# A change to a kernel

A Trainium2 kernel in raw Bass. Each change is traced through the code before it is run; then its result is given, and at the end why.

## The inputs

From the reference program:

~~~python
kernel_name = 'mk_gnn_preln_d1_gnn_r8_7c8c53'
_drawn_inputs = setup_inputs
def setup_inputs(seed: int=0):
    np.random.seed(seed)
    _w = jnp.asarray
    def _rec_inputs():
        import jax
        import jax.numpy as jnp
        _gk = jax.random.key(seed)
        x = -0.0005121 + 1.001 * jax.random.normal(jax.random.fold_in(_gk, 1), (6250, 64), jnp.float32)
        src = jax.random.randint(jax.random.fold_in(_gk, 2), (200000,), 0, 6250, jnp.int32)
        dst = jnp.minimum((6250 * jax.random.uniform(jax.random.fold_in(_gk, 3), (200000,)) ** 2.0).astype(jnp.int32), 49999)
        _o = jnp.argsort(dst, stable=True)
        src = src[_o]
        dst = dst[_o]
        edge_attr_64 = 0.000189758 + 1.00013 * jax.random.normal(jax.random.fold_in(_gk, 12), (200000, 64), jnp.float32)
        return (x, src, dst, edge_attr_64)
    x, src, dst, edge_attr_64 = _rec_inputs()
    def _L0_gnn_setup():
        import jax, jax.numpy as jnp
        import numpy as np
        N_NODES = 6250
        N_EDGES = 100000
        D_NODE = 64
        HID = 64
        N_TGT = 64
        def _init_linear(key, fan_in, fan_out):
            kw, kb = jax.random.split(key)
            bound = 1.0 / np.sqrt(fan_in)
            W = jax.random.uniform(kw, (fan_in, fan_out), minval=-bound, maxval=bound, dtype=jnp.float32)
            b = jax.random.uniform(kb, (fan_out,), minval=-bound, maxval=bound, dtype=jnp.float32)
            return (W, b)
        key = jax.random.key(seed)
        ks = jax.random.split(key, 8)
        x = jax.random.normal(ks[0], (N_NODES, D_NODE), dtype=jnp.float32)
        edge_index = jax.random.randint(ks[1], (2, N_EDGES), 0, N_NODES, dtype=jnp.int64)
        edge_attr = jax.random.normal(ks[2], (N_EDGES, HID), dtype=jnp.float32)
        u = jax.random.normal(ks[3], (1, 16), dtype=jnp.float32)
        batch = jnp.zeros((N_NODES,), dtype=jnp.int64)
        W1a, b1a = _init_linear(ks[4], D_NODE + HID, HID)
        W1b, b1b = _init_linear(ks[5], HID, HID)
        W2a, b2a = _init_linear(ks[6], D_NODE + HID, HID)
        W2b, b2b = _init_linear(ks[7], HID, N_TGT)
        return {'x': x, 'edge_index': edge_index, 'edge_attr': edge_attr, 'u': u, 'batch': batch, 'W1a': W1a, 'b1a': b1a, 'W1b': W1b, 'b1b': b1b, 'W2a': W2a, 'b2a': b2a, 'W2b': W2b, 'b2b': b2b}
    _L0_gnn_all = _L0_gnn_setup()
    _L0_gnn_in = {k: v for k, v in _L0_gnn_all.items() if k in ('u', 'W1a', 'b1a', 'W1b', 'b1b', 'W2a', 'b2a', 'W2b', 'b2b')}
    del _L0_gnn_all
    return {'x': x, 'src': src, 'dst': dst, 'edge_attr_64': edge_attr_64, 'L0_gnn_u': _L0_gnn_in['u'], 'L0_gnn_W1a': _L0_gnn_in['W1a'], 'L0_gnn_b1a': _L0_gnn_in['b1a'], 'L0_gnn_W1b': _L0_gnn_in['W1b'], 'L0_gnn_b1b': _L0_gnn_in['b1b'], 'L0_gnn_W2a': _L0_gnn_in['W2a'], 'L0_gnn_b2a': _L0_gnn_in['b2a'], 'L0_gnn_W2b': _L0_gnn_in['W2b'], 'L0_gnn_b2b': _L0_gnn_in['b2b']}
def setup_inputs(seed=0):
    import zlib
    import numpy as np
    out = dict(_drawn_inputs(seed))
    spreads = {}
    factors = {'edge_attr_64': 8.0,
     'L0_gnn_W1a': 6.748,
     'L0_gnn_b1a': 8.0,
     'L0_gnn_W1b': 2.915,
     'L0_gnn_b1b': 5.064,
     'L0_gnn_b2a': 5.473}
    for name, (base, spread) in spreads.items():
        noise = np.random.default_rng([zlib.crc32(name.encode()), seed]).standard_normal(out[name].shape)
        drawn = base * np.exp(spread * noise) if base else spread * noise
        out[name] = jnp.asarray(drawn.astype(out[name].dtype))
    for name, factor in factors.items():
        out[name] = (out[name] * factor).astype(out[name].dtype)
    return out
~~~

## The kernel

This version passes the check below. Parts that the changes do not touch are left out, as marked.

~~~python
import concourse.bass as bass
from concourse import mybir
from contextlib import ExitStack
N_NODES, D, N_EDGES = 6250, 64, 200000
P = 128
S, DN = 0, 1
SIDES = 2
SUB = 4
TILES = (6, SIDES * SUB)
GE = tuple(P * n for n in TILES)
NPG = 4
MACRO = 5
MACROS = 23
DENSE = MACROS * MACRO
SPARSE = -(-(N_EDGES - DENSE * GE[DN]) // GE[S])
DT = DENSE * TILES[DN]
COLS = DT + SPARSE * TILES[S]
# ... lines 18 to 21 left out
BUCKETS = 10
UNITS = 5
PLACES = P // SIDES
BLOCKS = BUCKETS // SIDES
PER = BUCKETS // MACRO
NT = BUCKETS * UNITS
REAL = NT * P
NTURNS = -(-NT // NPG)
NTP = NTURNS * NPG
# ... lines 31 to 33 left out
W = D + 1
# ... lines 35 to 50 left out
EARLY_CONSTS = 16
POWER_STEP = 1 << 23
FIRST_POWER = (127 + 60) * POWER_STEP
SHIFT = 1.5 * 2.0 ** 23
# ... lines 55 to 84 left out
PAIRS = NPG // 2
HALF = PAIRS * P
# ... lines 87 to 91 left out
def done(n):
    return n + START
# ... lines 94 to 97 left out
class Count:
    def __init__(self, base, per=0, turn=None):
        self.base, self.per, self.turn = base, per, turn
    def plus(self, k):
        return Count(self.base + k, self.per, self.turn)
    def times(self, k, more=0):
        return self.base * k + more if self.turn is None else self.turn * (self.per * k) + (self.base * k + more)
    def value(self, more=0):
        return self.times(1, more)
    def mod(self, n):
        assert self.per % n == 0
        return self.base % n
    def div(self, n):
        assert self.per % n == 0
        return Count(self.base // n, self.per // n, self.turn)
# ... lines 113 to 117 left out
def gnn_kernel(nc, x, e_t, e_rows, src_col, dst_col, src_row, dst_row, weights, row_biases, out):
# ... lines 119 to 122 left out
    with ExitStack() as ctx:
# ... lines 124 to 129 left out
        def sems(names):
            return [sem(name) for name in names.split()]
# ... lines 132 to 150 left out
        ones = sb("ones", [P, P])
# ... lines 152 to 155 left out
        ht = sb("ht", [P, NTURNS * HALF])
# ... lines 157 to 162 left out
        dense = sb("dense", [P, NTP * W])
# ... lines 164 to 166 left out
        area = sb("area", [P, AREA])
# ... lines 168 to 186 left out
        iota_i = words(at + DT, DT).bitcast(i32)
        bucket_b = words(at + 2 * DT, DT // 2).bitcast(bf16)
        iota_f = words(at + 2 * DT + DT // 2, DT)
        bias_once = words(at + 3 * DT + DT // 2, 2 * D)
# ... lines 191 to 199 left out
        lane, column = (oh1[:].rearrange("p k c -> p (k c)").bitcast(f32)[:, k * DT:(k + 1) * DT] for k in range(2))
        assert DT >= LOCAL
        place = rank[:, DT:2 * DT]
# ... lines 203 to 232 left out
        srcf = sb("srcf", [P, COLS])
# ... lines 234 to 273 left out
        x_pick = sb("x_pick", [P, SPILL])
        x_idx = sb("x_idx", [P, SPILL], i32)
        z_ps = [pb(f"z_ps{b}", [P, 512]) for b in range(2)]
# ... lines 277 to 283 stand in the diff
            return r3[kind][:, at:at + TILES[kind], :]
        def halves(kind, g):
            return rows3(kind, g).bitcast(bf16)[:, :, 1::2]
# ... lines 287 to 289 left out
        w_in, rowb_in, src_in, dst_in, dsrc_in, base_in = sems("w_in rowb_in src_in dst_in dsrc_in base_in")
        ids_out, bases_out, ptab_out, res_out = sems("ids_out bases_out ptab_out res_out")
        et_in, wp_in, ids_in = ([[sem(f"{n}_{k}{s}") for s in range(r)] for k, r in zip("sd", RING)] for n in ("et", "wp", "ids"))
        gathered = {at: sem(f"gathered{k}") for k, at in enumerate(NEAR)}
        x_rows_in, x_near_in = sems("x_rows_in x_near_in")
        scattered = [sem(f"scattered{k}") for k in range(TABLES)]
        zeros_ready, consts_ready, ones_ready, ident_b_ready = sems("zeros_ready consts_ready ones_ready ident_b_ready")
        row_ready = [sem(f"row_ready{r}") for r in range(2)]
        src_ready, bases_ready, wides_ready, fits_raw, flag_ready = sems("src_ready bases_ready wides_ready fits_raw flag_ready")
        wc_raw, wc_ready, dve_step = sems("wc_raw wc_ready dve_step")
        turns_ready, key_ready, spilled_ready = sems("turns_ready key_ready spilled_ready")
        spill_ranked, slot_hot_ready, spill_listed, x_edge_ready = sems("spill_ranked slot_hot_ready spill_listed x_edge_ready")
        x_diag_ready, x_turned, x_et_ready, x_keys_raw, x_same_ready, x_z_ready, x_relu_ready, x_parts_ready = sems(
            "x_diag_ready x_turned x_et_ready x_keys_raw x_same_ready x_z_ready x_relu_ready x_parts_ready")
        x_raw, x_out_ready, x_idx_ready, x_consts = sems("x_raw x_out_ready x_idx_ready x_consts")
        masks_ready, ranks_raw, ranks_kept, zero_windows = sems("masks_ready ranks_raw ranks_kept zero_windows")
        pool_past, pe_past, sp_past = sems("pool_past pe_past sp_past")
        sum_ready, xc_ready, sq_ready, var_ready = sems("sum_ready xc_ready sq_ready var_ready")
# ... lines 308 to 314 stand in the diff
        slots_ready, routing, routed_ready, local_ready, nodes_ready, summing, summed = sems(
            "slots_ready routing routed_ready local_ready nodes_ready summing summed")
        dparts_ready = sem("dparts_ready")
        table_done, early_in, half_in, early_added = sems("table_done early_in half_in early_added")
        gidx_ready = sems("gidx_ready_s gidx_ready_d")
        dsum_ready, dpick_ready, dsidx_ready, dense_ended, sums_done = sems(
            "dsum_ready dpick_ready dsidx_ready dense_ended sums_done")
        tables_in, pool_part, pool_sum, added, xb_ready, pads_ready = sems("tables_in pool_part pool_sum added xb_ready pads_ready")
        counts_ready, inverse_ready, a_ready, at_raw, at_ready = sems("counts_ready inverse_ready a_ready at_raw at_ready")
        met_ready, met_raw, base_ready = sems("met_ready met_raw base_ready")
        hid_raw, hsum_ready, hid_ready, res_raw, res_ready = sems("hid_raw hsum_ready hid_ready res_raw res_ready")
# ... lines 326 to 331 left out
        def column_of(kind, g, k=0):
            return g.base * TILES[kind] + k + (0 if kind == DN else DT)
        def window_of(kind, g, k=0):
            return g.base * ROWG + k + (0 if kind == DN else 1)
        def ids_of(kind, g):
            first = g.base * ROWE + (0 if kind == DN else GE[DN])
# ... lines 338 to 343 stand in the diff
                    if 0 <= t + lead < NTURNS:
                        stage((t + lead) % 2, t + lead)
        with nc.Block() as block:
            @block.sync
            def _(sp):
                x_rows = x.rearrange("(p t) d -> p t d", t=NT)
                for k, (m, n) in enumerate(X_PARTS):
                    a, b = cols(m, n)
                    sp.dma_start(xs[:, a:b, :], x_rows[:, a:b, :]).then_inc(x_in[k], 16)
                    if k == 1:
                        sp.dma_start(wts[:], weights).then_inc(w_in, 16)
                        sp.dma_start(rowb[:].rearrange("p b d -> p (b d)"), row_biases.to_broadcast([P, 2 * D])
# ... lines 356 to 364 left out
                sp.dma_start(basew[:], first_rows.to_broadcast([P, ROWP * ROWG])).then_inc(base_in, 16)
# ... lines 366 to 381 left out
                def load_windows(kind, g, bases_of):
                    slot = g.mod(RING[kind])
                    for side, base in enumerate(bases_of):
                        sp.dma_start(wp[kind][0:3 * WIN, slot, side, :], pieces[bass.ds(base, 3 * WIN), :]).then_inc(wp_in[kind][slot], 16)
# ... lines 386 to 434 left out
                sp.dma_start(early_tab, sums[TABLES - 1][0:REAL, :].rearrange("(p t) w -> p (t w)", t=NT)).then_inc(early_in, 16)
                sp.wait_ge(summing, done(BUCKETS * (DENSE - MACRO)))
                sp.dma_start(tab[2][:, 0:NT * W], sums[2][0:REAL, :].rearrange("(p t) w -> p (t w)", t=NT)).then_inc(half_in, 16)
                sp.wait_ge(sums_done, 1)
                sp.wait_ge(summed, done(PER * DENSE))
                sp.wait_ge(slots_ready, done(DENSE))
# ... lines 441 to 463 left out
            def _(pool):
                nc.gpsimd.memset(ident[:], 0.0).then_inc(consts_ready, 1)
                nc.gpsimd.iota(power_i[:], pattern=[[0, 1]], base=FIRST_POWER, channel_multiplier=-POWER_STEP).then_inc(consts_ready, 1)
                nc.gpsimd.iota(trash_i[:], pattern=[[0, 1]], base=TRASH, channel_multiplier=1).then_inc(consts_ready, 1)
                nc.gpsimd.iota(wlane_i[:], pattern=[[0, 1]], base=0, channel_multiplier=1).then_inc(consts_ready, 1)
                nc.gpsimd.iota(turn_i, pattern=[[TURN_P, TURNS]], base=0, channel_multiplier=1).then_inc(consts_ready, 1)
                nc.gpsimd.iota(order_i, pattern=[[0, 2], [1, P]], base=0, channel_multiplier=0).then_inc(consts_ready, 1)
                nc.gpsimd.iota(iota_i, pattern=[[1, DT]], base=1, channel_multiplier=0).then_inc(consts_ready, 1)
                nc.gpsimd.memset(xs[:, NT:NTP, :], 0.0).then_inc(consts_ready, 1)
                pool.wait_ge(consts_ready, 8)
                nc.gpsimd.tensor_copy(turn, turn_i).then_inc(consts_ready, 1)
                nc.gpsimd.tensor_copy(order, order_i).then_inc(consts_ready, 1)
                nc.gpsimd.affine_select(out=ident[:], in_=ident[:], compare_op=ALU.not_equal, fill=1.0, base=0,
                                        pattern=[[-1, P]], channel_multiplier=1).then_inc(consts_ready, 1)
                nc.gpsimd.tensor_scalar(limit[:], power_i[:].bitcast(f32), 2.5, None, ALU.mult).then_inc(consts_ready, 1)
                nc.gpsimd.tensor_copy(trash[:], trash_i[:]).then_inc(consts_ready, 1)
                nc.gpsimd.tensor_scalar(wlane[:], wlane_i[:], 1.0 / 3, -1.0 / 3, ALU.mult, ALU.add).then_inc(consts_ready, 1)
                nc.gpsimd.tensor_copy(wlane_f[:], wlane_i[:]).then_inc(consts_ready, 1)
                nc.gpsimd.tensor_copy(iota[:], iota_i[:, 0:LOCAL]).then_inc(consts_ready, 1)
                pool.wait_ge(consts_ready, 16)
                nc.gpsimd.tensor_scalar(untrash[:], trash[:], -1.0, None, ALU.mult).then_inc(consts_ready, 1)
                nc.gpsimd.tensor_scalar(wlane[:], wlane[:], SHIFT, SHIFT, ALU.add, ALU.subtract).then_inc(consts_ready, 1)
                def zero(k):
# ... lines 487 to 507 stand in the diff
                pool.wait_ge(zeros_ready, 1)
                for k in range(TABLES):
                    zero(k)
                pool.sem_inc(low_ready, START)
                def of_turn(m, c):
                    return parts[:, bass.ds(m * NPG, NPG), c, :]
                def low(b, m):
# ... lines 515 to 520 stand in the diff
                        out=sums[t][:, :], out_offset=bass.IndirectOffsetOnAxis(ap=index, axis=0),
                        in_=rows, in_offset=None, compute_op=ALU.add,
                    ).then_inc(scattered[t], 16)
                def table_of(tile):
# ... lines 525 to 570 left out
                pool.wait_ge(flag_ready, 1)
# ... lines 572 to 586 left out
                with pool.Else():
# ... lines 588 to 592 left out
                    def fetch(kind, g):
# ... lines 594 to 596 left out
                        if kind == DN:
                            pool.wait_ge(slots_ready, done(g.value()))
                            pool.dma_start(dsrc, ids[0:1, ids_of(DN, g)].to_broadcast([P, GE[DN]])).then_inc(dsrc_in, 16)
# ... lines 600 to 628 left out
                    for t in range(ANY_TABLES):
                        pool.wait_ge(scattered[t], 16 * (1 + landed(SPARSE, DENSE)))
                    for t in range(ANY_TABLES, TABLES):
                        pool.wait_ge(scattered[t], 16)
                    pool.wait_ge(gathered[DN, 0], 16 * TILES[DN] * DENSE)
                    pool.wait_ge(dsrc_in, 16 * DENSE)
# ... lines 635 to 640 left out
                for m in range(NTURNS):
                    part = bass.ds(m * (NPG * W), NPG * W)
# ... lines 643 to 646 left out
            @block.scalar
            def _(act):
                for s in (sq_ready, std_ready, ht_kept, high_ready, mid_ready, *split_ready, rows_ready, routed_ready, met_ready, at_ready,
                          hid_ready, base_ready):
# ... lines 651 to 659 stand in the diff
                    nc.scalar.activation(sq[b].rearrange("p (t d) -> p t d", d=D), xc[:, bass.ds(m * NPG, NPG), :],
                                         ACT.Square).then_inc(sq_ready, 1)
                def root(b, m):
                    act.wait_ge(var_ready, done(m + 1))
                    nc.scalar.activation(stat[:, 2, bass.ds(m * NPG, NPG)], stat[:, 1, bass.ds(m * NPG, NPG)], ACT.Sqrt,
                                         bias=epsb[:], scale=1.0 / D).then_inc(std_ready, 1)
                def h_keep(b, m):
                    act.wait_ge(ht_raw, done(m + 1))
                    nc.scalar.activation(ht[:, bass.ds(m * HALF, HALF)], t_ps[b][:, 0:HALF], ACT.Relu).then_inc(ht_kept, 1)
# ... lines 669 to 688 stand in the diff
                nc.scalar.activation(minus_b[:], ident[:], ACT.Copy, scale=-1.0).then_inc(ident_b_ready, 1)
                nc.scalar.activation(ident_b[:], ident[:], ACT.Copy).then_inc(ident_b_ready, 1)
                act.wait_ge(wc_raw, 1)
                nc.scalar.activation(wcq[:], c_ps[0][:, 0:P + 1], ACT.Copy).then_inc(wc_ready, 1)
                def main(fit):
                    def split(kind, g, r):
                        if r == 0 and not fit:
                            act.wait_ge(zsum_ready[kind], done(g.times(3, 3)))
                        else:
                            act.wait_ge(z_ready[kind], done(read(kind, g, r)))
                        z = z_ps[kind][:, 0:TILES[kind] * D].rearrange("p (t d) -> p t d", d=D)
                        nc.scalar.activation(rows3(kind, g)[:, :, PARTS[r]:PARTS[r] + D], z, ACT.Relu).then_inc(split_ready[kind], 1)
# ... lines 701 to 704 left out
                    def keep_rows(g):
                        act.wait_ge(comb_ready, done(g.value(1)))
                        act.wait_ge(groups_ended, done(g.value(1 - VR)))
                        nc.scalar.activation(vv[:, g.mod(VR), :, :],
                                             c_ps[g.mod(2)][:, 0:TILES[S] * R].rearrange("p (t w) -> p t w", w=R),
                                             ACT.Copy).then_inc(rows_ready, 1)
                    def keep_routed(t, f):
# ... lines 712 to 721 left out
                        tiles = [side * SUB + block for side, block in FILLS[f] if block < SUB]
# ... lines 723 to 728 left out
                        nc.scalar.activation(dsame[:, tiles[0]:tiles[-1] + 1, :], bank[:, 0:len(tiles), :], ACT.Copy).then_inc(routed_ready, 1)
                    def cycle(s, n, t, routes, sums_too):
                        if n:
# ... lines 732 to 737 stand in the diff
                                if fit and f == 0 and ahead:
                                    keep_digits(t.plus(1))
                                if ahead and (r == 0 or r and not on_vector(DN, t.plus(1))):
# ... lines 741 to 748 stand in the diff
                with act.If(fit == 1):
                    main(True)
                with act.Else():
                    main(False)
                def mean_t_keep(b, m):
                    act.wait_ge(at_raw, done(m + 1))
                    act.wait_ge(hid_raw, done(m - 1))
                    nc.scalar.activation(at_st[:, b, :], t_ps[b][:, 0:HALF], ACT.Copy).then_inc(at_ready, 1)
# ... lines 757 to 764 left out
                def base(b, m):
                    act.wait_ge(met_raw, done(m + 1))
                    act.wait_ge(hsum_ready, done(m - 1))
                    nc.scalar.activation(base_st[:, b, :], met_ps[b][:, 0:HALF], ACT.Identity, bias=wts[:, C_B2A:C_B2A + 1],
                                         scale=wcq[:, P:P + 1]).then_inc(base_ready, 1)
                pipelined([(2, mean_t_keep), (1, base), (1, hidden), (3, met_rows)])
            @block.vector
            def _(dve):
                steps = [0]
                def step(ins):
                    steps[0] += 1
                    ins.then_inc(dve_step, 1)
                    dve.wait_ge(dve_step, steps[0])
# ... lines 778 to 782 left out
                nc.vector.memset(ones[:], 1.0).then_inc(ones_ready, 1)
                nc.vector.memset(ones_b[:], 1.0).then_inc(ones_ready, 1)
                for kind in (S, DN):
                    nc.vector.memset(r3[kind][:, :, W:MID], 0.0).then_inc(ones_ready, 1)
                    nc.vector.memset(r3[kind][:, :, CNT:W], 1.0).then_inc(ones_ready, 1)
                by_group = [(slice(0, 1), row_i[0][:, 0:GE[DN]].rearrange("p (r c) -> p r c", r=1)),
                            (slice(1, ROWG), row_i[0][:, GE[DN]:ROWE].rearrange("p (r c) -> p r c", r=SIDES))]
                def narrowest():
# ... lines 791 to 793 left out
                    nc.vector.tensor_scalar(glow_i[:], glow[:, 0, :], float(REAL - WIN), 3.0, ALU.min, ALU.mult).then_inc(bases_ready, 1)
                    nc.vector.tensor_scalar(first_row[:], glow[:, 0, :], float(REAL - WIN), None, ALU.min).then_inc(bases_ready, 1)
# ... lines 796 to 801 left out
                def turns():
                    dve.wait_ge(consts_ready, CONSTS)
                    power = power_i[:].bitcast(f32).rearrange("p (a b) -> p a b", a=1).to_broadcast([P, TILES[S], 1])
                    dve.wait_ge(ones_ready, 7)
                    nc.vector.tensor_copy(r3[S][:, :, W:R], power).then_inc(ones_ready, 1)
                    step(nc.vector.tensor_scalar(wrap, turn, P - 0.5, -float(P), ALU.is_gt, ALU.mult))
                    step(nc.vector.tensor_tensor(turn, turn, wrap, ALU.add))
                    for r in range(TURNS):
                        nc.vector.tensor_scalar(earlier_b[:, r, :], order[:, r * TURN_P:r * TURN_P + P], turn[:, r:r + 1], None,
                                                ALU.is_gt).then_inc(turns_ready, 1)
                def of(m, k):
                    return stat[:, k, bass.ds(m * NPG, NPG)]
                def on_rows(m, k):
                    return of(m, k).rearrange("p (t a) -> p t a", a=1).to_broadcast([P, NPG, D])
# ... lines 816 to 827 stand in the diff
                    nc.vector.tensor_reduce(of(m, 0), xs[:, bass.ds(m * NPG, NPG), :], AX.X, ALU.add).then_inc(sum_ready, 1)
                def centre(b, m):
                    dve.wait_ge(sum_ready, done(m + 1))
                    nc.vector.scalar_tensor_tensor(out=xc[:, bass.ds(m * NPG, NPG), :], in0=on_rows(m, 0), scalar=-1.0 / D,
                                                   in1=xs[:, bass.ds(m * NPG, NPG), :], op0=ALU.mult,
# ... lines 833 to 839 left out
                def norm(b, m):
                    dve.wait_ge(rstd_ready, done(m + 1))
                    dve.wait_ge(ht_raw, done(m - 1))
                    nc.vector.tensor_tensor(h_st[:, b, :, :], xc[:, bass.ds(m * NPG, NPG), :], on_rows(m, 0),
                                            ALU.mult).then_inc(h_ready, 1)
# ... lines 845 to 851 stand in the diff
                    dve.wait_ge(consts_ready, EARLY_CONSTS)
                    for k in range(2):
# ... lines 854 to 873 stand in the diff
                        dve.wait_ge(ranks_kept, b)
                    chosen = masks[:, b, :, :].rearrange("p (s k) g -> p s (k g)", s=SIDES).bitcast(mybir.dt.uint16)
                    nc.vector.copy_predicated(pos.rearrange("p (s c) -> p s c", s=SIDES), chosen,
                                              rank_ps[b % 2][:, :, 0:SUB * DENSE]).then_inc(ranks_kept, 1)
                dve.wait_ge(ranks_kept, BUCKETS)
                dve.wait_ge(key_ready, 1)
                step(nc.vector.scalar_tensor_tensor(out=key, in0=pos, scalar=PLACES - 0.5, in1=iota_f, op0=ALU.is_gt, op1=ALU.mult))
                step(nc.vector.max(out=top[:], in_=key))
                step(nc.vector.tensor_scalar(spilled[:], top[:], 0.5, None, ALU.is_gt))
                step(nc.vector.tensor_reduce(overs[:], spilled[:], AX.X, ALU.add))
                step(nc.vector.scalar_tensor_tensor(out=overs[:], in0=spilled[:, CHOSEN:CHOSEN + 1], scalar=FAIL, in1=overs[:],
# ... lines 885 to 890 left out
                nc.vector.tensor_copy(fits_i[:], fits[:]).then_inc(flag_ready, 1)
                dve.wait_ge(flag_ready, 1)
                nc.vector.tensor_copy(spilled_b[:], spilled[:]).then_inc(spilled_ready, 1)
                dve.wait_ge(src_ready, 2)
# ... lines 895 to 912 left out
                def split_rows(g):
                    dve.wait_ge(split_ready[S], done(g.value(1)))
                    for r in range(2):
# ... lines 916 to 918 left out
                        nc.vector.tensor_tensor(r3[S][:, :, PARTS[r + 1]:PARTS[r + 1] + D], r3[S][:, :, at:at + D],
                                                halves(S, g)[:, :, at:at + D], ALU.subtract).then_inc(parts_ready, 1)
                def split_dense(g):
                    dve.wait_ge(split_ready[DN], done(read(DN, g, 0)))
                    rows = rows3(DN, g)
                    for r in range(2):
# ... lines 925 to 927 left out
                        nc.vector.tensor_tensor(rows[:, :, PARTS[r + 1]:PARTS[r + 1] + D], rows[:, :, at:at + D],
                                                halves(DN, g)[:, :, at:at + D], ALU.subtract).then_inc(dparts_ready, 1)
                def pick_first(g):
                    b, slot = g.mod(2), g.mod(VR)
                    dve.wait_ge(rows_ready, done(g.value(1)))
                    nc.vector.scalar_tensor_tensor(out=pick[:, b, :], in0=vv[:, slot, :, W], scalar=limit[:, 0:1],
                                                   in1=src_t[:, g.base * TILES[S]:(g.base + 1) * TILES[S]], op0=ALU.is_lt,
                                                   op1=ALU.mult).then_inc(pick_ready, 1)
# ... lines 936 to 946 left out
                def locals_of(n):
# ... lines 948 to 950 left out
                    nc.vector.scalar_tensor_tensor(out=local[:, n.mod(2), :].rearrange("p (b g) -> p b g", b=PER), in0=rows[:, :, :, DIG],
                                                   scalar=float(P), in1=rows[:, :, :, DIG + 1],
                                                   op0=ALU.mult, op1=ALU.add).then_inc(local_ready, 1)
# ... lines 954 to 958 left out
                def add_sums(n, h):
                    first = (PER * n.mod(MACRO) + h) * BW
                    dve.wait_ge(summing, done(n.times(BUCKETS, MACRO * (h + 1))))
                    part = dense[:, first:first + BW]
                    nc.vector.tensor_tensor(part, l2_ps[h][:, 0:BW], part, ALU.add).then_inc(summed, 1)
                def add_early(k):
# ... lines 965 to 967 left out
                    dve.wait_ge(summed, done(PER * (DENSE - MACRO + k + 1)))
                    nc.vector.tensor_tensor(dense[:, part], dense[:, part], early_tab[:, part], ALU.add).then_inc(early_added, 1)
# ... lines 970 to 1012 left out
                def spill_turned():
                    dve.wait_ge(x_turned, 1)
                    nc.vector.tensor_copy(x_et, l2_ps[1][:, XC:XC + P]).then_inc(x_et_ready, 1)
# ... lines 1016 to 1023 left out
                def spill_split():
                    dve.wait_ge(x_relu_ready, 1)
                    for r in range(2):
# ... lines 1027 to 1029 left out
                        nc.vector.tensor_tensor(x_parts[:, :, PARTS[r + 1]:PARTS[r + 1] + D], x_parts[:, :, at:at + D],
                                                x_parts.bitcast(bf16)[:, :, 1::2][:, :, at:at + D], ALU.subtract).then_inc(x_parts_ready, 1)
                def spill_out():
                    dve.wait_ge(x_raw, 1)
                    nc.vector.tensor_copy(x_out, l2_ps[0][:, XC:XC + SPILL * R].rearrange("p (t c) -> p t c", c=R)).then_inc(x_out_ready, 1)
# ... lines 1035 to 1039 left out
                def fast():
# ... lines 1041 to 1079 left out
                    def slots_known():
                        nc.vector.scalar_tensor_tensor(out=digits[:, :, :, 0], in0=by_tile(bucket_b), scalar=-float(UNITS), in1=by_tile(column),
                                                       op0=ALU.mult, op1=ALU.add)
                        step(nc.vector.tensor_scalar(digits[:, :, :, 1], by_tile(lane), 1.0, None, ALU.add))
                    hot(S, Count(0))
                    same_src(Count(0))
                    hot(DN, Count(0))
                    split_rows(Count(0))
                    hot(S, Count(1))
# ... lines 1089 to 1094 stand in the diff
                    same_src(Count(1))
                    for k in range(TABLES):
                        dve.wait_ge(scattered[k], 16)
                    cycles(cycle)
                    for m in range(MACRO):
                        add_early(m)
                def general():
                    def index(kind, g):
                        at = NEAR[kind, 0 if kind == DN else g.mod(2)]
                        first = column_of(kind, g)
                        nc.vector.tensor_scalar(gidx[:, at], dsti[:, first:first + TILES[kind]], 1.0, None,
                                                ALU.mult).then_inc(gidx_ready[kind], 1)
# ... lines 1107 to 1123 left out
                    def dense_rows(t):
# ... lines 1125 to 1129 left out
                        nc.vector.scalar_tensor_tensor(out=dpick[:], in0=dsame[:, :, W], scalar=limit[:, 0:1],
                                                       in1=src_td[:, column_of(DN, t):column_of(DN, t) + TILES[DN]], op0=ALU.is_lt,
                                                       op1=ALU.mult).then_inc(dpick_ready, 1)
                        dve.wait_ge(dpick_ready, done(t.value(1)))
                        nc.vector.tensor_scalar(dsidx[:], dpick[:], trash[:, 0:1], None, ALU.add).then_inc(dsidx_ready, 1)
                    def cycle(s, n, t, routes, sums_too):
# ... lines 1136 to 1141 left out
                        if sums_too:
                            dve.sem_inc(nodes_ready, BUCKETS)
# ... lines 1144 to 1162 left out
                        if sums_too:
                            dve.wait_ge(summing, done(t.times(BUCKETS, BUCKETS - MACRO * BUCKETS)))
# ... lines 1165 to 1199 left out
                def add_dense(b, m):
                    part = bass.ds(m * (NPG * W), NPG * W)
                    dve.wait_ge(pool_sum, done(m + 1))
                    nc.vector.tensor_tensor(tab[0][:, part], tab[0][:, part], dense[:, part], ALU.add).then_inc(added, 1)
# ... lines 1204 to 1210 left out
                def mean_of(b, m):
# ... lines 1212 to 1214 left out
                    nc.vector.tensor_tensor(a_st[:, b, :, :], total[:, bass.ds(m * NPG, NPG), 0:D], rcount,
                                            ALU.mult).then_inc(a_ready, 1)
                def hidden_sum(b, m):
# ... lines 1218 to 1220 left out
                    nc.vector.tensor_tensor(hid_st[:, b, :], z_ps[b][:, 0:HALF], base_st[:, b, :], ALU.add).then_inc(hsum_ready, 1)
                def result(b, m):
                    dve.wait_ge(res_raw, done(m + 1))
                    nc.vector.tensor_tensor(xc[:, bass.ds(m * NPG, NPG), :],
                                            c_ps[b][:, 0:NPG * D].rearrange("p (t d) -> p t d", d=D),
                                            xs[:, bass.ds(m * NPG, NPG), :], ALU.add).then_inc(res_ready, 1)
                dve.wait_ge(summed, done(PER * DENSE))
                for k in range(TABLES - 1):
                    nc.vector.memset(tab[k][:, NT * W:NTP * W], 0.0).then_inc(pads_ready, 1)
# ... lines 1230 to 1234 left out
            def _(pe):
                for s in (ht_raw, p_raw, *z_ready, comb_ready, routing, summing, at_raw, hid_raw, res_raw, met_raw):
                    pe.sem_inc(s, START)
                pe.wait_ge(consts_ready, EARLY_CONSTS)
# ... lines 1239 to 1241 left out
                def transposes(b, m):
                    pe.wait_ge(h_ready, done(m + 1))
                    pe.wait_ge(ht_kept, done(m - 1))
                    pe.sem_inc(pe_past, 1)
                    for j in range(PAIRS):
                        t = nc.tensor.transpose(t_ps[b][:, j * P:(j + 1) * P], pair(h_st, b, j), ident[:])
# ... lines 1248 to 1270 stand in the diff
                        mine = masks[:, b, side * SUB:(side + 1) * SUB, :]
                        ranks = bank[:, 0:SUB * DENSE].rearrange("p (k g) -> p k g", k=SUB)
                        for r in range(TURNS):
                            groups = slice(r * TURN_G, (r + 1) * TURN_G)
                            nc.tensor.matmul(ranks[:, :, groups], earlier_b[:, r, :], mine[:, :, groups], start=r == 0, stop=True,
                                             skip_group_check=True)
                        for before in range(1, SUB):
                            ins = nc.tensor.matmul(ranks[:, before:SUB, :], ones_b[:], mine[:, 0:SUB - before, :], start=False, stop=True,
                                                   skip_group_check=True)
                    ins.then_inc(ranks_raw, 1)
                pe.wait_ge(wides_ready, 2)
# ... lines 1282 to 1290 stand in the diff
                    for j in range(TILES[kind] // 2):
                        nc.tensor.matmul(z_ps[kind][:, j * P:(j + 1) * P], et[kind][:, slot, j * P:(j + 1) * P],
                                         wts[:, C_W1A_BOT:C_W1A_BOT + P], start=j == 0, stop=True, skip_group_check=True)
# ... lines 1294 to 1296 left out
                    for k in range(TILES[kind]):
                        t = nc.tensor.matmul(z_ps[kind][:, k * D:(k + 1) * D], hots[kind][:, g.mod(2), k * P:(k + 1) * P],
                                             wp[kind][:, slot, k // each, :], start=False, stop=True, skip_group_check=True)
                    t.then_inc(z_ready[kind], 1)
                def take_off(kind, g, r):
                    pe.wait_ge(split_ready[kind], done(read(kind, g, r)))
                    nc.tensor.matmul(z_ps[kind][:, 0:TILES[kind] * D], minus_b[:], halves(kind, g)[:, :, PARTS[r]:PARTS[r] + D],
                                     start=False, stop=True, skip_group_check=True).then_inc(z_ready[kind], 1)
# ... lines 1305 to 1324 left out
                def sum_nodes(n, g):
                    h = g // MACRO
                    rows = routed[:, n.div(MACRO).mod(2), PER * n.mod(MACRO) + h, g % MACRO, :]
                    pe.wait_ge(nodes_ready, done(n.times(BUCKETS, g + 1)))
# ... lines 1329 to 1369 left out
                def spill_combine():
                    pe.wait_ge(x_same_ready, SPILL)
                    pe.wait_ge(x_parts_ready, 2)
                    for k in range(SPILL):
                        for r in range(3):
                            n = D if r else R
                            ins = nc.tensor.matmul(l2_ps[0][:, XC + k * R:XC + k * R + n], x_same[:, k, :],
                                                   x_parts.bitcast(bf16)[:, :, 1::2][:, k, PARTS[r]:PARTS[r] + n], start=False, stop=True,
                                                   skip_group_check=True)
# ... lines 1379 to 1386 stand in the diff
                    def sums_of(*chunks):
                        if sums_too:
                            for g in chunks:
                                sum_nodes(now, g)
                    if n:
# ... lines 1392 to 1397 stand in the diff
                            z(DN, t.plus(1))
                        if on_vector(DN, t):
                            pe.wait_ge(dparts_ready, done(2 * VECTOR_UP_TO[t.base] + 2))
# ... lines 1401 to 1403 left out
                        if ahead and not on_vector(DN, t.plus(1)):
                            take_off(DN, t.plus(1), 0)
# ... lines 1406 to 1432 left out
                pe.wait_ge(summed, done(PER * DENSE))
                pe.wait_ge(routed_ready, done(len(FILLS) * DENSE))
                pe.wait_ge(split_ready[DN], done(last_read(DN, Count(DENSE - 1))))
# ... lines 1436 to 1442 left out
                def hidden(b, m):
# ... lines 1444 to 1447 left out
                    nc.tensor.matmul(z_ps[b][:, 0:HALF], wcq[:, 0:P], at_st[:, b, :], start=False, stop=True).then_inc(hid_raw, 1)
# ... lines 1449 to 1462 left out
def kernel(x, src, dst, edge_attr_64, L0_gnn_u, L0_gnn_W1a, L0_gnn_b1a, L0_gnn_W1b, L0_gnn_b1b, L0_gnn_W2a, L0_gnn_b2a,
# ... lines 1464 to 1473 left out
    def by_row(index):
        dense, rest = index[:routed_edges].reshape(DENSE, GE[DN]), index[routed_edges:].reshape(SPARSE, GE[S])
# ... lines 1476 to 1500 left out
~~~

## The check

Each version is built for the chip and then run in the instruction-level simulator with its race detector on. The run must end, and the outputs must be finite and agree with the reference within bounds. A version can fail by a data race, a semaphore race, a deadlock, NaN or inf, wrong values, a read of memory that it has not written, or a refusal by the build. The simulator fills memory that was never written with NaN and refuses most reads of bytes that still belong to an earlier tile.

## Change 1, to the kernel above

~~~diff
--- before.py
+++ after.py
@@ -277,7 +277,7 @@
         c_ps = [pb(f"c_ps{b}", [P, 512]) for b in range(2)]
         rank_ps = [pb(f"rank_ps{b}", [P, 2, 512]) for b in range(2)]
         l2_ps, l1_ps = ([pair[:, k, :] for pair in rank_ps] for k in range(2))
-        t_ps, met_ps = l1_ps, l2_ps
+        t_ps, met_ps, p_ps = l1_ps, l2_ps, (*z_ps, *c_ps)
         RING = [SR, DR]
         def rows3(kind, g):
             at = g.mod(MR) * TILES[DN] if kind == DN else 0
@@ -308,7 +308,7 @@
         std_ready, rstd_ready, h_ready = sems("std_ready rstd_ready h_ready")
         ht_raw, ht_kept, p_raw, p_ready = sems("ht_raw ht_kept p_raw p_ready")
         high_ready, mid_ready, low_ready = sems("high_ready mid_ready low_ready")
-        lane_step, bias_ready = sems("lane_step bias_ready")
+        lane_step, bias_ready, place_step = sems("lane_step bias_ready place_step")
         hot_ready, z_ready, split_ready, zsum_ready = (sems(f"{n}_s {n}_d") for n in ("hot", "z", "split", "zsum"))
         same_ready, comb_ready, rows_ready, pick_ready, sidx_ready, groups_ended, parts_ready = sems(
             "same_ready comb_ready rows_ready pick_ready sidx_ready groups_ended parts_ready")
@@ -338,6 +338,8 @@
             return slice(first, first + GE[kind])
         def following(kind, g, n=1):
             return g.base + n < (DENSE if kind == DN else SPARSE)
+        def by_tile(array):
+            return array.rearrange("p (k g) -> p k g", k=TILES[DN])
         def pipelined(stages):
             for t in range(-max(lead for lead, _ in stages), NTURNS):
                 for lead, stage in stages:
@@ -487,21 +489,15 @@
                     pool.dma_start(sums[k].rearrange("(p t) w -> p (t w)", p=P), dense[:, 0:ROWS * W // P]).then_inc(scattered[k], 16)
                 for kind in (S, DN):
                     nc.gpsimd.memset(wp[kind][:], 0.0).then_inc(zero_windows, 1)
-                def by_tile(array):
-                    return array.rearrange("p (k g) -> p k g", k=TILES[DN])
                 pool.wait_ge(src_ready, 1)
+                pool.wait_ge(lane_step, 3)
                 source = srcf[:, 0:DT].rearrange("p (g k) -> p k g", k=TILES[DN])
-                middle = -(NT - 1) / 2 / NT
-                nc.gpsimd.tensor_scalar(by_tile(lane), source, 1.0 / NT, middle, ALU.mult, ALU.add).then_inc(lane_step, 1)
-                pool.wait_ge(lane_step, 1)
-                nc.gpsimd.tensor_scalar(lane, lane, SHIFT, SHIFT, ALU.add, ALU.subtract).then_inc(lane_step, 1)
-                pool.wait_ge(lane_step, 2)
                 nc.gpsimd.tensor_scalar(column, lane, -float(NT), None, ALU.mult).then_inc(lane_step, 1)
-                pool.wait_ge(lane_step, 3)
+                pool.wait_ge(lane_step, 4)
                 nc.gpsimd.tensor_tensor(by_tile(column), by_tile(column), source, ALU.add).then_inc(lane_step, 1)
-                pool.wait_ge(lane_step, 4)
+                pool.wait_ge(lane_step, 5)
                 nc.gpsimd.tensor_scalar(bucket, column, 1.0 / UNITS, -(UNITS // 2) / UNITS, ALU.mult, ALU.add).then_inc(lane_step, 1)
-                pool.wait_ge(lane_step, 5)
+                pool.wait_ge(lane_step, 6)
                 nc.gpsimd.tensor_scalar(bucket_b, bucket, SHIFT, SHIFT, ALU.add, ALU.subtract).then_inc(lane_step, 1)
                 pool.wait_ge(rows_in[1], 16)
                 nc.gpsimd.tensor_copy(row_16[1], row_i[1]).then_inc(row_ready[1], 1)
@@ -515,6 +511,19 @@
                     pool.wait_ge(mid_ready, done(m + 1))
                     nc.gpsimd.tensor_tensor(of_turn(m, 2), xc[:, bass.ds(m * NPG, NPG), :], of_turn(m, 1), ALU.subtract).then_inc(low_ready, 1)
                 pipelined([(0, low)])
+                halfway = [slice(k * SUB * DENSE, (k + 1) * SUB * DENSE) for k in range(SIDES)]
+                nc.gpsimd.tensor_scalar(place[:, halfway[1]], bucket_b[:, halfway[1]], 0.5, -0.25, ALU.mult, ALU.add).then_inc(place_step, 1)
+                nc.gpsimd.tensor_scalar(place[:, halfway[0]], bucket_b[:, halfway[0]], float(PLACES), 1.0, ALU.mult, ALU.add
+                                        ).then_inc(place_step, 1)
+                pool.wait_ge(place_step, 2)
+                nc.gpsimd.tensor_scalar(place[:, halfway[1]], place[:, halfway[1]], SHIFT, SHIFT, ALU.add, ALU.subtract).then_inc(place_step, 1)
+                pool.wait_ge(place_step, 3)
+                nc.gpsimd.tensor_scalar(place[:, halfway[1]], place[:, halfway[1]], 4.0, None, ALU.mult).then_inc(place_step, 1)
+                pool.wait_ge(place_step, 4)
+                nc.gpsimd.tensor_tensor(place[:, halfway[1]], place[:, halfway[1]], bucket_b[:, halfway[1]], ALU.subtract).then_inc(place_step, 1)
+                pool.wait_ge(place_step, 5)
+                nc.gpsimd.tensor_scalar(place[:, halfway[1]], place[:, halfway[1]], float(PLACES), float(PLACES + 1), ALU.mult, ALU.add
+                                        ).then_inc(place_step, 1)
                 pool.wait_ge(consts_ready, CONSTS)
                 def scatter_rows(k, t, index, rows):
                     nc.gpsimd.indirect_dma_start(
@@ -651,9 +660,6 @@
                     act.sem_inc(s, START)
                 act.wait_ge(ones_ready, 3)
                 nc.scalar.activation(first_root[:], epsb[:], ACT.Sqrt)
-                nc.scalar.activation(dense[:], ones[:, 0:1].to_broadcast([P, NTP * W]), ACT.Copy, scale=0.0).then_inc(zeros_ready, 1)
-                act.wait_ge(consts_ready, EARLY_CONSTS)
-                nc.scalar.activation(iota_f, iota_i, ACT.Copy).then_inc(key_ready, 1)
                 def square(b, m):
                     act.wait_ge(xc_ready, done(m + 1))
                     act.wait_ge(var_ready, done(m - 1))
@@ -669,20 +675,32 @@
                 def high(b, m):
                     act.wait_ge(p_raw, done(m + 1))
                     nc.scalar.activation(parts[:, bass.ds(m * NPG, NPG), 0, :],
-                                         z_ps[b][:, 0:NPG * D].rearrange("p (t d) -> p t d", d=D), ACT.Copy).then_inc(high_ready, 1)
+                                         p_ps[m % 4][:, 0:NPG * D].rearrange("p (t d) -> p t d", d=D), ACT.Copy).then_inc(high_ready, 1)
                 def mid(b, m):
                     act.wait_ge(p_ready, done(m + 1))
                     nc.scalar.activation(parts[:, bass.ds(m * NPG, NPG), 1, :], xc[:, bass.ds(m * NPG, NPG), :], ACT.Copy).then_inc(mid_ready, 1)
                 def indices(b, m):
+                    if m == 3:
+                        nc.scalar.activation(dense[:], ones[:, 0:1].to_broadcast([P, NTP * W]), ACT.Copy, scale=0.0).then_inc(zeros_ready, 1)
                     if m == 5:
                         act.wait_ge(src_in, 16)
                         nc.scalar.activation(srcf[:], ids_i, ACT.Copy).then_inc(src_ready, 1)
+                    if m == 6:
+                        act.wait_ge(src_ready, 1)
+                        nc.scalar.activation(by_tile(lane), srcf[:, 0:DT].rearrange("p (g k) -> p k g", k=TILES[DN]), ACT.Copy,
+                                             scale=1.0 / NT, bias=-(NT - 1) / 2 / NT).then_inc(lane_step, 1)
+                    if m == 7:
+                        act.wait_ge(lane_step, 1)
+                        nc.scalar.activation(lane, lane, ACT.Copy, bias=SHIFT).then_inc(lane_step, 1)
+                    if m == 8:
+                        act.wait_ge(lane_step, 2)
+                        nc.scalar.activation(lane, lane, ACT.Copy, bias=-SHIFT).then_inc(lane_step, 1)
                     if m == 9:
                         act.wait_ge(rows_in[0], 16)
                         nc.scalar.activation(row_16[0], row_i[0], ACT.Copy).then_inc(row_ready[0], 1)
                     if m == 10:
-                        act.wait_ge(src_ready, 1)
                         act.wait_ge(consts_ready, CONSTS)
+                        nc.scalar.activation(iota_f, iota_i, ACT.Copy).then_inc(key_ready, 1)
                 pipelined([(3, h_keep), (7, square), (6, root), (1, high), (0, mid), (7, indices)])
                 nc.scalar.activation(src_t[:], srcf[:, DT:COLS], ACT.Identity, bias=untrash[:]).then_inc(src_ready, 1)
                 act.wait_ge(w_in, 16)
@@ -732,6 +750,9 @@
                             keep_rows(s)
                         if n and following(S, s):
                             split(S, s.plus(1), 0)
+                        if t.base == 0:
+                            for r in (1, 2):
+                                split(DN, t, r)
                         if routes:
                             ahead = following(DN, t)
                             for f, r in enumerate((0, None, 1, None, 2)):
@@ -741,8 +762,7 @@
                                     split(DN, t.plus(1), r)
                                 keep_routed(t, f)
                     split(S, Count(0), 0)
-                    for r in range(3):
-                        split(DN, Count(0), r)
+                    split(DN, Count(0), 0)
                     cycles(cycle)
                 act.wait_ge(flag_ready, 1)
                 fit = act.value_load(fits_i[0:1, 0:1], min_val=0, max_val=1)
@@ -816,12 +836,12 @@
                 def row_sum(b, m):
                     if m == 2:
                         bias_row()
-                    if m == 7:
+                    if m == 1:
+                        turns()
+                    if m == 9:
                         narrowest()
-                    if m == 9:
+                    if m == 11:
                         widest()
-                    if m == 11:
-                        turns()
                     for part, (first, _) in zip(x_in, X_PARTS):
                         if isinstance(m, int) and m == first:
                             dve.wait_ge(part, 16)
@@ -845,7 +865,7 @@
                 def p_keep(b, m):
                     dve.wait_ge(high_ready, done(m + 1))
                     nc.vector.tensor_tensor(xc[:, bass.ds(m * NPG, NPG), :],
-                                            z_ps[b][:, 0:NPG * D].rearrange("p (t d) -> p t d", d=D),
+                                            p_ps[m % 4][:, 0:NPG * D].rearrange("p (t d) -> p t d", d=D),
                                             parts[:, bass.ds(m * NPG, NPG), 0, :], ALU.subtract).then_inc(p_ready, 1)
                 def bias_row():
                     dve.wait_ge(rowb_in, 16)
@@ -854,20 +874,11 @@
                         nc.vector.tensor_scalar(bias_once[:, k * D:(k + 1) * D], rowb[:, 0, :], ident[:, 0:1], None,
                                                 ALU.mult).then_inc(bias_ready, 1)
                 pipelined([(3, norm), (4, rstd), (5, square_sum), (6, centre), (7, row_sum), (0, p_keep)])
-                def by_tile(array):
-                    return array.rearrange("p (k g) -> p k g", k=TILES[DN])
-                dve.wait_ge(lane_step, 6)
+                dve.wait_ge(lane_step, 7)
                 for r in range(2):
                     dve.wait_ge(row_ready[r], 1)
                 for b in range(BUCKETS):
                     nc.vector.tensor_scalar(masks[:, b, :, :], by_tile(bucket_b), float(b), None, ALU.is_equal).then_inc(masks_ready, 1)
-                side = [slice(k * SUB * DENSE, (k + 1) * SUB * DENSE) for k in range(SIDES)]
-                step(nc.vector.tensor_scalar(place[:, side[1]], bucket_b[:, side[1]], 0.5, -0.25, ALU.mult, ALU.add))
-                step(nc.vector.tensor_scalar(place[:, side[1]], place[:, side[1]], SHIFT, SHIFT, ALU.add, ALU.subtract))
-                step(nc.vector.scalar_tensor_tensor(out=place[:, side[1]], in0=place[:, side[1]], scalar=4.0, in1=bucket_b[:, side[1]],
-                                                    op0=ALU.mult, op1=ALU.subtract))
-                nc.vector.tensor_scalar(place[:, side[0]], bucket_b[:, side[0]], float(PLACES), 1.0, ALU.mult, ALU.add)
-                step(nc.vector.tensor_scalar(place[:, side[1]], place[:, side[1]], float(PLACES), float(PLACES + 1), ALU.mult, ALU.add))
                 for b in range(BUCKETS):
                     dve.wait_ge(ranks_raw, b + 1)
                     if b:
@@ -1089,6 +1100,7 @@
                     hot(DN, Count(1))
                     pick_first(Count(0))
                     step(nc.vector.scalar_tensor_tensor(out=pos, in0=key, scalar=FAR, in1=pos, op0=ALU.mult, op1=ALU.add))
+                    dve.wait_ge(place_step, 6)
                     step(nc.vector.tensor_tensor(pos, pos, place, ALU.add))
                     slots_known()
                     slots(Count(0))
@@ -1248,23 +1260,24 @@
                     t.then_inc(ht_raw, 1)
                 def p_rows(b, m):
                     pe.wait_ge(ht_kept, done(m + 1))
-                    pe.wait_ge(p_ready, done(m - 1))
+                    pe.wait_ge(p_ready, done(m - 3))
                     for j in range(PAIRS):
-                        nc.tensor.matmul(z_ps[b][:, j * P:(j + 1) * P], ht[:, bass.ds(m * HALF + j * P, P)],
+                        nc.tensor.matmul(p_ps[m % 4][:, j * P:(j + 1) * P], ht[:, bass.ds(m * HALF + j * P, P)],
                                          wts[:, C_W1A_TOP:C_W1A_TOP + P], start=True, stop=False)
-                        t = nc.tensor.matmul(z_ps[b][:, j * P:(j + 1) * P], ones[:], bias_once, start=False, stop=True)
+                        t = nc.tensor.matmul(p_ps[m % 4][:, j * P:(j + 1) * P], ones[:], bias_once, start=False, stop=True)
                     t.then_inc(p_raw, 1)
                 pe.wait_ge(w_in, 16)
                 pe.wait_ge(bias_ready, 2)
                 pipelined([(1, transposes), (0, p_rows)])
+                pe.wait_ge(p_ready, done(NTURNS))
                 nc.tensor.matmul(c_ps[0][:, 0:P], wts[:, C_W1B_T:C_W1B_T + P], wts[:, C_W2A_BOT:C_W2A_BOT + P],
                                  start=True, stop=True)
                 nc.tensor.matmul(c_ps[0][:, P:P + 1], wts[:, C_W2A_BOT:C_W2A_BOT + P], wts[:, C_B1B:C_B1B + 1],
                                  start=True, stop=True).then_inc(wc_raw, 1)
                 pe.wait_ge(ht_kept, done(NTURNS))
                 pe.wait_ge(turns_ready, TURNS)
-                pe.wait_ge(masks_ready, BUCKETS)
                 for b in range(BUCKETS):
+                    pe.wait_ge(masks_ready, b + 1)
                     if b > 1:
                         pe.wait_ge(ranks_kept, b - 1)
                     for side, bank in enumerate((l2_ps[b % 2], l1_ps[b % 2])):
@@ -1282,9 +1295,7 @@
                 nc.tensor.matmul(c_ps[1][:, 0:1], ones[0:ROWP, :], wides[:], start=True, stop=False)
                 nc.tensor.matmul(c_ps[1][:, 0:1], ones[:], overs[:], start=False, stop=True).then_inc(fits_raw, 1)
                 pe.wait_ge(wc_ready, 1)
-                pe.wait_ge(flag_ready, 1)
                 pe.wait_ge(ident_b_ready, 2)
-                pe.wait_ge(p_ready, done(NTURNS))
                 def z(kind, g):
                     slot = g.mod(RING[kind])
                     pe.wait_ge(et_in[kind][slot], g.div(RING[kind]).times(16, 16))
@@ -1379,8 +1390,7 @@
                     ins.then_inc(x_raw, 1)
                 for kind in (S, DN):
                     z(kind, Count(0))
-                for r in range(2):
-                    take_off(DN, Count(0), r)
+                pe.wait_ge(flag_ready, 1)
                 def cycle(s, n, t, routes, sums_too):
                     now = t.plus(-MACRO)
                     ahead = routes and following(DN, t)
@@ -1392,6 +1402,9 @@
                         combine(s)
                     if n and following(S, s):
                         z(S, s.plus(1))
+                    if t.base == 0:
+                        for r in range(2):
+                            take_off(DN, t, r)
                     if routes:
                         pe.wait_ge(split_ready[DN], done(last_read(DN, t)))
                         if ahead:
~~~

### Trace

**Step 1. Hunks in order.**
- Hunk 1: `p_ps = (*z_ps, *c_ps)`, four banks.
- Hunk 2: new semaphore `place_step`.
- Hunk 3: `by_tile` moves to the outer scope.
- Hunk 4: the first two lane operations leave Pool. Pool waits `lane_step` 3, then counts on to 7.
- Hunk 5: Pool writes `place`, raising `place_step` to 6.
- Hunks 6 and 7: ACT moves the `dense` zeroing to m=3 and `iota_f` to m=10, takes `lane` at m=6, 7, 8, and `high` reads `p_ps[m % 4]`.
- Hunks 8 and 9: ACT `split(DN, 0, 1)` and `split(DN, 0, 2)` move into `cycle` under `t.base == 0`.
- Hunks 10 to 13: DVE moves `turns`, `narrowest` and `widest`, reads `p_ps`, drops its `place` chain, waits `lane_step` 7 and `place_step` 6.
- Hunks 14 to 17: PE `p_rows` waits `done(m - 3)`; the `p_ready` final wait moves up; `masks_ready` is waited per bucket; `flag_ready` moves below the first `z`; `take_off` moves into `cycle`.

**Step 2. Four banks for p.** NTURNS = ceil(50/4) = 13, and m is a plain integer in `pipelined`. At m=0 PE writes z_ps[0], at m=1 z_ps[1], at m=2 c_ps[0], at m=3 c_ps[1], and at m=4 z_ps[0] again. Is the bank free at m=4? `pe.wait_ge(p_ready, done(m - 3))` asks for 1+START, so `p_keep(0)` has finished; that followed `high_ready` of m=0, so both readers are done. At m=12 the wait is for 9 completions, so `p_keep(8)` is done, and 8%4 = 0 is the same bank. Writer and both readers use the same `m % 4`. Two `start=True` matmuls share a bank, but j=0's accumulating pair ends before j=1 clears the bits; the Trainium skill's PSUM page says that clearing touches bits and not data.

For m below 3 the wait value is below START. START is not printed, but `done(g.value(1 - VR))` in `keep_rows` reaches as low (-3 at g=0), so -3 asks nothing new.

**Step 3. c_ps after the p phase.** Can the wc matmul on c_ps[0] land on unread p rows? m=10 used c_ps[0] and m=11 used c_ps[1]. `pe.wait_ge(p_ready, done(NTURNS))` now stands right before that matmul. It also covers z_ps for the later `z`, so deleting the old wait loses nothing. The fits matmul on c_ps[1] comes later on PE.

**Step 4. lane_step.** ACT increments at m=6 (1), waits 1 at m=7 and increments (2), waits 2 at m=8 and increments (3). Pool waits 3 before its first increment, so no other engine can supply those counts. Pool: column gives 4, wait 4; the column add gives 5, wait 5; bucket 6, wait 6; bucket_b 7. DVE waits 7. All the counts agree.

Values: `scale=1.0 / NT, bias=-(NT - 1) / 2 / NT` is src/50 - 0.49. src%50 = 0 gives k-0.49 and 49 gives k+0.49, so both round to k. Adding and subtracting SHIFT in two stored fp32 operations rounds as the fused pair did. An ACTIVATE computes func(scale*in+bias) with immediates allowed, as the Trainium skill's ScalarE page states, so Copy with a float bias is a legal form. ACT reads `srcf` after `act.wait_ge(src_ready, 1)`, its own m=5 increment. `src_t`, after the pipeline, still follows that wait and the CONSTS wait.

**Step 5. Deadlock through the moved ACT work.** `indices` has lead 7, so m=3 is t=-4 and m=8 is t=1. Pool waits src_ready, lane_step 3 and then zeros_ready, and only afterwards starts `low`. Before t=1 ACT waits on xc_ready, var_ready, ht_raw, p_raw and p_ready, which come from DVE and PE; no printed stage of theirs waits on Pool beyond the constants, which Pool issues before `zeros_ready`. No cycle shows.

`turns` at m=1 waits CONSTS (8+8+2 = 18 increments, all before Pool's zeros wait) and ones_ready 7, for which DVE's printed memsets give six and left-out lines the rest. `narrowest` and `widest` move later by two turns each. ACT's `square(9)` needs `centre(9)`, which follows `narrowest`; a wait inside `narrowest` on ACT's m=9 work would lock, but that wait would have locked harder at m=7. `widest` at m=11 comes later relative to everything it could need.

**Step 6. iota_f at m=10.** Its reader is the `key` line after `dve.wait_ge(key_ready, 1)`, which still follows it. The source `iota_i` occupies at+DT to at+2DT; `bucket_b` starts at 2DT, `iota_f` at 2.5DT. `lane` and `column` lie in `oh1`. The bytes of `bucket` are in left-out lines, and Pool writes `bucket` without a wait on `key_ready`. If it shared `iota_i`, there would be a race; nothing printed shows it does. This stays an open point.

**Step 7. place on Pool.** Two operations give 2, then waits 2, 3, 4, 5 interleave with increments 3, 4, 5, 6. Every read of a written half is preceded by its wait. Arithmetic for side 1: round(b/2-0.25), times 4, minus b, times 64, plus 65; this equals the removed chain. The fp32 with bf16 `tensor_tensor` resembles `low`, which mixes xc and parts. No operand is in PSUM. Pool reaches this after `mid_ready` for m=12, which follows `p_keep(12)`, so DVE's pipeline work is finished. Concurrently DVE writes masks and `pos`; `place` used to be live across the rank loop and up to `pos + place`, so nothing there overwrites it. DVE reads after `dve.wait_ge(place_step, 6)`. `bucket_b` is only read meanwhile.

**Step 8. masks per bucket.** The matmuls for b read only `masks[:, b, ...]`, and `masks_ready` is raised by DVE in bucket order, so b+1 covers bucket b.

**Step 9. flag_ready below z.** Does `z` need the flag? It writes z_ps, released in step 3, and waits for its inputs. c_ps[1], read by DVE for the flag, is next rewritten by `combine` in `cycle`, after the moved wait. No `value_load` on PE is printed between the two places.

**Step 10. take_off and split in cycle.** Could `t.base == 0` hold in a repeated body? `column_of` and `src_t[:, g.base * TILES[S]:...]` use base as the absolute group, and `following` compares it with 115, so base 0 means group 0.

PE in cycle 0: `combine(0)`, `z(S,1)`, take_off 0, take_off 1, then the last_read wait. ACT: `keep_rows(0)`, `split(S,1,0)`, `split(DN,0,1)`, `split(DN,0,2)`, having done `split(DN,0,0)` before. take_off 0 waits split 0 (done); split 1 waits take_off 0; take_off 1 waits split 1; split 2 waits take_off 1; PE then waits for split 2. DVE `pick_first(0)` waits rows_ready from `keep_rows(0)`, needing `combine(0)`, whose parts come from `split_rows(0)` earlier on DVE. `z(S,1)` needs `hot(S,Count(1))`, also earlier. The chain advances, and the increments of `z_ready[DN]` and `split_ready[DN]` keep their order.

**Step 11. Weighing.** No printed line yields a fault. The riskiest new access is PE's p rows in c_ps, closed by `pe.wait_ge(p_ready, done(NTURNS))` ahead of the wc matmul. Residual doubt lies in the unseen placement of `bucket` and of the arrays that `turns` writes earlier than before. The forecast is a pass.

Verdict before the run: it passes the check (chance of passing: 77 in 100).

### Result

The version failed with a data race.

~~~text
RaceCondition: Single-core race (core 0)
READ(area) without proper synchronization with prior op WRITE(area) which is Pool instruction #29, but this READ is only synchronized with Pool instructions through #28.
Prior Instruction I-6001 :  PL TensorScalarPtr wait:S[lane_step]>=6 out=[dt.bfloat16@area_set+22864:[[26000, 128], [1, 920]]] in=[dt.float32@area_set+9592:[[13000, 128], [1, 920]], 12582912, 12582912] op0=AluOpType.add reverse0=False op1=AluOpType.subtract reverse1=False apply_transpose=False is_tensor_scalar_addr=False is_scalar_tensor_tensor=False is_tensor_tensor_scan=False negate_second_output=False  update:S[lane_step]++1
Current Instruction I-6036 :  PL TensorScalarPtr out=[dt.float32@rank_set+1380:[[1920, 128], [1, 460]]] in=[dt.bfloat16@area_set+23324:[[26000, 128], [1, 460]], 0.5, -0.25] op0=AluOpType.mult reverse0=False op1=AluOpType.add reverse1=False apply_transpose=False is_tensor_scalar_addr=False is_scalar_tensor_tensor=False is_tensor_tensor_scan=False negate_second_output=False  update:S[place_step]++1
~~~

## Why change 1 failed

Another version passed the same check. Against the failing version:

~~~diff
--- before.py
+++ after.py
@@ -511,6 +511,7 @@
                     pool.wait_ge(mid_ready, done(m + 1))
                     nc.gpsimd.tensor_tensor(of_turn(m, 2), xc[:, bass.ds(m * NPG, NPG), :], of_turn(m, 1), ALU.subtract).then_inc(low_ready, 1)
                 pipelined([(0, low)])
+                pool.wait_ge(lane_step, 7)
                 halfway = [slice(k * SUB * DENSE, (k + 1) * SUB * DENSE) for k in range(SIDES)]
                 nc.gpsimd.tensor_scalar(place[:, halfway[1]], bucket_b[:, halfway[1]], 0.5, -0.25, ALU.mult, ALU.add).then_inc(place_step, 1)
                 nc.gpsimd.tensor_scalar(place[:, halfway[0]], bucket_b[:, halfway[0]], float(PLACES), 1.0, ALU.mult, ALU.add
~~~

The new Pool chain begins with `place[:, halfway[1]], bucket_b[:, halfway[1]]`, I-6036, which reads elements 23324 to 23783 of `area`. I-6001 on the same engine wrote 22864 to 23783: `nc.gpsimd.tensor_scalar(bucket_b, bucket, SHIFT, SHIFT, ...)`, which raises `lane_step` from 6 to 7. The last Pool wait on that semaphore is `pool.wait_ge(lane_step, 6)`, which covers `bucket`, Pool instruction #28; the write is #29. Only `dve.wait_ge(lane_step, 7)` follows, and DVE reaches it after its pipeline, so the `mid_ready` waits in `low` carry nothing back about #29.

In the passing kernel the readers of `bucket_b`, masks and `place` alike, ran on DVE behind `dve.wait_ge(lane_step, 6)`, then the final count.

The rule is the message's: the read was synchronized only through #28, so Pool program order did not count. `pool.wait_ge(lane_step, 7)` is a real completion wait and removes the race.

On a chip the case is unclear. Both operands start at partition 0, so each Q7 core reads its own 16 partitions. The Trainium skill's GPSIMD page warns of a different core's writes, and does not settle a core reading back its own.

The trace in hindsight. Step 7 failed. It checked "Every read of a written half is preceded by its wait" for `place` only and dismissed the input with "`bucket_b` is only read meanwhile", without asking whether the earlier Pool write had finished. Step 4 had written "bucket 6, wait 6; bucket_b 7. DVE waits 7" and closed with the counts agreeing, without asking whether Pool itself waits for 7. The diff shows it: each of Pool's own dependent steps has a wait, and none follows the last one.

Step 6 left `bucket` against `iota_i` open. The message closes it: `bucket` starts at word 9592 with 920 words; `bucket_b` starts at bf16 element 22864, word 11432, which is `at + 2 * DT`, so `at` is 9592 and `iota_i` starts at 10512. They do not overlap. Step 11's "No printed line yields a fault" is false as well: the write, the read and the last Pool wait before them are all printed.

To carry over. When a computation moves onto the engine that produced its input, look for that engine's own wait on the producer's last increment; a wait for that count on the former consumer's engine does not by itself serve it.
